# A change to a kernel

A Trainium2 kernel in raw Bass. Each change is traced through the code before it is run; then its result is given, and at the end why.

## The kernel

This version passes the check below. Parts that the changes do not touch are left out, as marked.

~~~python
import concourse.bass as bass
from concourse import mybir
from contextlib import ExitStack
def adaln_ffn_kernel(nc: bass.Bass, x, cond, fside, w0, b0, w1, b1, w2, b2, mixw, mixb, ffa, ffb, ffr,
                     convw, ctxw, wmain, lora_a, lora_b, gw1, gb1, gamma, beta, gw2, gb2, out):
    fp32 = mybir.dt.float32
    fp32r = mybir.dt.float32r
    ALU = mybir.AluOpType
    ACT = mybir.ActivationFunctionType
    AXX = mybir.AxisListType.X
    P = 128
    NB, C, H = x.shape
    K0 = mixw.shape[0]
    E0, R0 = ffa.shape[0], ffa.shape[1]
    ER0 = E0 * R0
    UC = ER0 + E0
    SCALE0 = 16.0 / float(R0) ** 0.5
    E1, R1 = lora_a.shape[0], lora_a.shape[2]
# ... lines 19 to 24 stand in the diff
    ALPHA = 1.0 / R1
    EPS = 1e-05
    BT = P // C
    NT = 4
    NS = NB // (BT * NT)
    Q = 4
    M = H // Q
    HC = H // P
    SH = 3
    ST = NT * H
# ... lines 35 to 37 left out
    with ctx:
        def sb(name, shape, dt=fp32):
            return ctx.enter_context(nc.sbuf_tensor(name, shape, dt))
        def sem(name):
            return ctx.enter_context(nc.semaphore(name))
        def row(v, axis, n):
            v = v.unsqueeze(axis)
            shape = list(v.shape)
            shape[axis] = n
            return v.broadcast_to(shape)
        def wait(eng, s, value):
            if not isinstance(value, int) or value > 0:
                eng.wait_ge(s, value)
        y_all = sb("y_all", [P, NS * ST])
# ... lines 52 to 59 stand in the diff
        o1 = [sb(f"o1_{i}", [P, Q, BT, C]) for i in range(2)]
        o1h = [sb(f"o1h{i}", [P, Q, P], fp32r) for i in range(2)]
        o1l = [sb(f"o1l{i}", [P, Q, P], fp32r) for i in range(2)]
# ... lines 63 to 67 left out
        b_hi = sb("b_hi", [P, H], fp32r)
        b_lo = sb("b_lo", [P, H], fp32r)
        ga = sb("ga", [P, Q, GC])
        cw = sb("cw", [P, SH, Q, C])
        lb_hi = sb("lb_hi", [P, H], fp32r)
        lb_lo = sb("lb_lo", [P, H], fp32r)
        gw2bd = sb("gw2bd", [P, NT, E1])
# ... lines 75 to 82 left out
        hs = sb("hs", [P, NT, G1])
        ha = sb("ha", [P, NT, G1])
        hb = sb("hb", [P, NT, G1])
        hr = sb("hr", [P, NT, G1])
        hT = sb("hT", [P, P])
        gb1_b = sb("gb1_b", [P, G1])
        gamma_b = sb("gamma_b", [P, G1])
        beta_b = sb("beta_b", [P, G1])
        gb2_b = sb("gb2_b", [P, E1])
        repmask = sb("repmask", [P, BT])
        upper = sb("upper", [P, E1, E1])
        sel0 = sb("sel0", [P, E0])
        sel1 = sb("sel1", [P, 2, E1])
        mhalf = sb("mhalf", [P, NT])
        small = sb("small", [P, 24, NT])
        sc0 = sb("sc0", [P, 8, NT, E0])
        pair0 = sb("pair0", [P, 2, NT, E0, E0])
# ... lines 100 to 106 stand in the diff
        at = [2 * ST]
        def early(parts, shape):
            n = 1
            for d in shape:
                n *= d
            a = y_all[0:parts, at[0]:at[0] + n]
            at[0] += n
            assert at[0] <= NS * ST
            if len(shape) == 1:
                return a
            names = "abcd"[:len(shape)]
            return a.rearrange(f"p ({' '.join(names)}) -> p {' '.join(names)}",
                               **{k: d for k, d in zip(names[1:], shape[1:])})
        wn = early(P, [HC, H])
# ... lines 121 to 154 left out
        ps_t = pb("ps_t")
        ps_v = pb("ps_v")
        ps_d = [pb("ps_d0"), pb("ps_d1")]
        ps_c = pb("ps_c")
        ps_g = pb("ps_g")
# ... lines 160 to 163 left out
        s_ld = {n: sem(f"ld_{n}") for n in ("cond", "w0", "w1", "w2", "b0", "b1", "b2", "side", "aw", "mixw", "mixb", "bn", "w", "gate", "ctx", "conv",
                                            "lora", "lora_a", "rows")}
# ... lines 166 to 169 left out
        names = ("condT", "pm", "h1", "ctxT", "b", "h2", "gw1", "att", "ctx", "rs", "attT", "mix0", "mix1")
        s_sp = {n: sem(f"setup_ps_{n}") for n in names}
        s_ss = {n: sem(f"setup_sb_{n}") for n in names}
        s_wps, s_whi, s_wlo = sem("w_ps"), sem("w_hi"), sem("w_lo")
        s_mps, s_msa, s_msd = sem("mix_ps"), sem("mix_copied_act"), sem("mix_copied_dve")
# ... lines 175 to 180 stand in the diff
        s_up, s_u = sem("u_ps"), sem("u_copied")
        s_bd, s_vb = sem("mixbd_ready"), sem("vbias_ready")
        s_vp, s_v = sem("v_ps"), sem("v_ready")
        s_df0, s_ex0 = sem("gate0_shifted"), sem("gate0_exp")
        s_c0 = sem("gate0_chain")
        s_gm, s_gtp, s_gt = sem("gm_ready"), sem("gmT_ps"), sem("gmT_copied")
        s_dp, s_x1 = sem("delta_ps"), sem("x1_ready")
        s_xpd, s_xpa, s_xph = sem("xp_dve"), sem("xp_act"), sem("xp_first_half")
# ... lines 189 to 195 stand in the diff
        s_rp, s_r = sem("router_ps"), sem("router_read")
        s_df1, s_ex1 = sem("gate1_shifted"), sem("gate1_exp")
# ... lines 198 to 202 left out
        s_lp, s_yo = sem("lora_ps"), [sem(f"out_ready{i}") for i in range(NT)]
        s_out = [[sem(f"out_stored{i}_{t}") for t in range(NT)] for i in range(2)]
# ... lines 205 to 212 stand in the diff
        ps_w = [ps_a[0], ps_a[1], ps_d[0], ps_d[1]]
        MG = C // 4
        GWC = NT * UC
        ps_m = [ps_c, ps_g, ps_d[0], ps_d[1]]
        def chain(eng, s, base):
            n = [0]
            def link(ins, now=True):
                n[0] += 1
                ins.then_inc(s, 1)
                if now:
                    eng.wait_ge(s, base + n[0])
            return link, n
        def shifted(i, u, into, first=0, tiles=NT):
            b, q = i // Q, i % Q
            return (into[C * q:C * q + C, b, first:first + tiles, 1:M + 1],
                    y_all[C * b:C * b + C, bass.ds(u * ST + first * H, tiles * H)]
# ... lines 229 to 234 stand in the diff
            with eng.Fori(1, NS // 2 - 1) as k:
                step(k * 2, 0, k)
# ... lines 237 to 239 left out
        def has(s, ahead):
            return not isinstance(s, int) or 0 <= s + ahead < NS
        def at_step(s, n):
            return isinstance(s, int) and s == n
        def upto(count, most):
            return min(count, most) if isinstance(count, int) else count
        block = ctx.enter_context(nc.Block())
        @block.sync
        def _(sp):
# ... lines 249 to 255 left out
            sp.dma_start(mbn, row(mixb, 1, BT)).then_inc(s_ld["mixb"], 16)
# ... lines 257 to 263 left out
            sp.dma_start(gw1n, gw1).then_inc(s_ld["gate"], 16)
            sp.dma_start(gw2n, row(gw2, 1, NT)).then_inc(s_ld["gate"], 16)
# ... lines 266 to 268 left out
            for e in range(E1):
                sp.dma_start(ga[:, :, G1 + e * R1:G1 + (e + 1) * R1],
                             lora_a[e].rearrange("(m q) r -> m q r", q=Q)).then_inc(s_ld["lora_a"], 16)
            wait(sp, s_cbias, 16)
            sp.dma_start(bias[0][:, :, :, :].rearrange("p t b c -> p (t b c)"),
                         cbias[0:NT * P].partition_broadcast(P)).then_inc(s_bias[0], 16)
            def step(s, par, k):
                if has(s, 0) and has(s, 2):
                    wait(sp, s_x1, s * NT + NT)
                    sp.dma_start(xs[par][:, :, :],
                                 x_v[bass.ds(s + 2, 1)].rearrange("s p t h -> p (s t) h")).then_inc(s_x[par], 16)
                if has(s, 0) and has(s, 1):
                    wait(sp, s_o1, s * NT)
# ... lines 282 to 295 left out
        def _(pool):
# ... lines 297 to 300 left out
            pool.memset(upper[:, :, :], 1.0).then_inc(s_id, 1)
# ... lines 302 to 313 left out
            pool.affine_select(out=upper[:, :, :], in_=upper[:, :, :], compare_op=ALU.is_gt, fill=0.0, base=0,
                               pattern=[[-1, E1], [1, E1]], channel_multiplier=0).then_inc(s_const, 1)
# ... lines 316 to 330 left out
            pool.memset(gw2bd[:, :, :], 0.0).then_inc(s_zero, 1)
            def mixing(u):
                wait(pool, s_vp, u)
                pool.tensor_tensor(
                    mixbd[:, :, :, :],
                    mix_all[:, :, bass.ds(u * (NT * BT), NT * BT)].rearrange("p o (t r) -> p t r o", r=BT),
                    row(row(repmask[:, :], 1, NT), 3, C), ALU.mult).then_inc(s_bd, 1)
                if isinstance(u, int) and u == 0:
                    pool.wait_ge(s_ss["rs"], 1)
                wait(pool, s_v, u)
                pool.tensor_tensor(vb[:, :, :], row(mixbias[:, bass.ds(u * NT, NT)], 2, UC),
                                   row(rs[:, :], 1, NT), ALU.mult).then_inc(s_vb, 1)
            def rstd(u):
                pool.wait_ge(s_var, u + 1)
                pool.tensor_tensor(small[:, 16, :], small[:, 15, :], mhalf[:, :], ALU.pow).then_inc(s_rstd, 1)
            pool.wait_ge(s_ld["bn"], 16 * E0)
            pool.tensor_copy(bn2, row(bn, 2, 2)).then_inc(s_bn, 1)
            for d, src in ((gb1_b, gb1), (gamma_b, gamma), (beta_b, beta), (gb2_b, gb2)):
# ... lines 349 to 351 left out
            pool.wait_ge(s_msd, MG // 2)
            pool.wait_ge(s_mbsb, 1)
# ... lines 354 to 369 stand in the diff
                wait(pool, s_ltp, u - 1)
                pool.tensor_tensor(
                    ltw[buffer].rearrange("p (t e r) -> p t e r", t=NT, e=E1),
                    tmp_all[:, bass.ds(u * (NT * ER1), NT * ER1)].rearrange("p (t e r) -> p t e r", t=NT, e=E1),
                    row(wst_all[:, bass.ds(u * NT, NT), 0, :], 3, R1), ALU.mult).then_inc(s_lt, 1)
            def split(s, par, k):
                if has(s, 2):
                    weigh(s + 2, par)
                if has(s, 0) and has(s, 1):
                    pool.wait_ge(s_lth, s + 2)
                    wait(pool, s_lp, s * NT)
                    pool.tensor_tensor(lt_lo[1 - par][:, :], lt[1 - par][:, :], lt_hi[1 - par][:, :].bitcast(fp32),
                                       ALU.subtract).then_inc(s_ltl, 1)
            steps(pool, split, -1, NS - 1)
        @block.scalar
        def _(act):
            act.dma_start(b0c, b0.rearrange("(p a) -> p a", a=1)).then_inc(s_ld["b0"], 16)
            act.dma_start(b1c, b1.rearrange("(p a) -> p a", a=1)).then_inc(s_ld["b1"], 16)
            def x_transposed(u, tiles=range(NT)):
                for t in tiles:
                    act.wait_ge(s_xtp, u * NT + t + 1)
                    if t == 0:
                        wait(act, s_up, u)
                    nc.scalar.activation(xT[:, t, :, :].rearrange("p c m -> p (c m)"), ps_a[t % 2][:, :],
                                         ACT.Copy).then_inc(s_xt, 1)
            def u_out(u):
                act.wait_ge(s_up, u + 1)
                wait(act, s_vp, u)
                nc.scalar.activation(u_sb[:, :, :].rearrange("p t c -> p (t c)"), ps_a[0][:, 0:NT * UC],
                                     ACT.Copy).then_inc(s_u, 1)
# ... lines 400 to 404 left out
            nc.scalar.activation(h1, ps_t[:, 0:P], ACT.Gelu, bias=b0c).then_inc(s_ss["h1"], 1)
            act.wait_ge(s_sp["h2"], 1)
            act.wait_ge(s_ld["b1"], 16)
            nc.scalar.activation(h2, ps_t[:, 0:P], ACT.Gelu, bias=b1c).then_inc(s_ss["h2"], 1)
            act.wait_ge(s_attd, 1)
            nc.scalar.activation(atte, att, ACT.Exp).then_inc(s_atte, 1)
            x_transposed(0, (0, 1))
            act.wait_ge(s_sp["mix0"], 1)
            nc.scalar.activation(mixn[:, 0:C // 2, :, :],
                                 row(ps_d[0][:, :].rearrange("p (o i) -> p o i", i=C), 2, BT), ACT.Copy)\
              .then_inc(s_ss["mix0"], 1)
            for g in range(0, MG, 2):
                act.wait_ge(s_mps, g + 1)
                nc.scalar.activation(mix_all[:, 4 * g:4 * g + 4, :].rearrange("p o b -> p (o b)"),
                                     ps_m[g % 4][:, :], ACT.Copy).then_inc(s_msa, 1)
                if g == 2:
                    x_transposed(0, (2, 3))
            u_out(0)
            x_transposed(1, (0, 1))
            gate0_exp(0)
            x_transposed(1, (2, 3))
            act.wait_ge(s_ss["ctx"], 1)
# ... lines 427 to 433 stand in the diff
                def o_hi(t):
                    act.wait_ge(s_o1, s * NT + t + 1)
                    wait(act, s_mp, s * NT + max(t - 1, 0))
# ... lines 437 to 447 stand in the diff
                        to, source = shifted(i, s + 1, xp[1 - par], first, tiles)
                        last = nc.scalar.activation(to, source, ACT.Copy)
                    return last
                def gm_out():
                    act.wait_ge(s_gtp, s + 2)
                    wait(act, s_dp, (s + 1) * NT)
                    nc.scalar.activation(gmT[:, :], ps_t[:, :], ACT.Copy).then_inc(s_gt, 1)
                def gate1_exp():
                    act.wait_ge(s_df1, s)
                    nc.scalar.activation(sc1[:, 2, :, :], sc1[:, 1, :, :], ACT.Exp).then_inc(s_ex1, 1)
                if at_step(s, -1):
                    gm_out()
                    u_out(1)
                    act.wait_ge(s_x1, 2)
# ... lines 462 to 467 stand in the diff
                if at_step(s, 0):
                    w_hi(2)
# ... lines 470 to 476 stand in the diff
                else:
                    if has(s, 1):
# ... lines 479 to 491 stand in the diff
                    act.wait_ge(s_x1, (s + 1) * NT + NT)
                    wait(act, s_cp, s * NT)
                    copies(3, 8)
                if has(s, 0):
# ... lines 496 to 503 stand in the diff
                    u_out(s + 2)
                if at_step(s, NS - 1):
                    ga_out(2)
                    o_hi(2)
                    ga_out(3)
                    o_hi(3)
                    return
                if has(s, 0):
                    o_hi(2)
# ... lines 513 to 523 stand in the diff
                if has(s, 1):
                    act.wait_ge(s_ltp, s + 2)
                    wait(act, s_lp, s * NT)
                    wait(act, s_ltl, s - 1)
                    last = nc.scalar.activation(lt_hi[1 - par][:, :], ps_a[1 - par][:, :], ACT.Copy)
                    if has(s, 0):
                        last = nc.scalar.activation(lt[1 - par][:, :], ps_a[1 - par][:, :], ACT.Copy)
# ... lines 531 to 533 left out
        def _(dve):
            link, n = chain(dve, s_sd, 0)
            V = nc.vector
            qm = "p (m q) -> p q m"
            mq = "p (q m) -> p q m"
            def gates0(u):
# ... lines 540 to 542 left out
                V.tensor_tensor(v[:, :, :], ps_v[:, 0:NT * UC].rearrange("p (t c) -> p t c", t=NT), vb[:, :, :],
                                ALU.add).then_inc(s_v, 1)
                dve.wait_ge(s_v, u + 1)
                lg = v[:, :, ER0:UC]
                link(V.reduce_max(small[:, 0, :], lg, AXX))
                V.tensor_tensor(sc0[:, 0, :, :], lg, row(small[:, 0, :], 2, E0), ALU.subtract).then_inc(s_df0, 1)
# ... lines 549 to 563 left out
                wait(dve, s_gtp, u)
                link(V.tensor_copy(gms[:, :, 0, :].bitcast(fp32r), gm[:, :, :]))
                V.tensor_tensor(gms[:, :, 1, :], gm[:, :, :], gms[:, :, 0, :], ALU.subtract).then_inc(s_gm, 1)
# ... lines 567 to 570 left out
            V.tensor_copy(condT, ps_c[:, 0:P]).then_inc(s_ss["condT"], 1)
# ... lines 572 to 575 left out
            V.tensor_scalar(att, att, sm[:, 0:1], None, ALU.subtract).then_inc(s_attd, 1)
# ... lines 577 to 579 left out
            V.tensor_scalar(att, atte, sm[:, 2:3], None, ALU.mult).then_inc(s_ss["att"], 1)
            dve.wait_ge(s_sp["attT"], 1)
            V.tensor_copy(attT, ps_v[0:K0, 0:P]).then_inc(s_ss["attT"], 1)
# ... lines 583 to 593 left out
            V.tensor_copy(pm[:, :, :].rearrange("p c u -> p (c u)"), ps_c[:, 0:HC * UC]).then_inc(s_ss["pm"], 1)
            dve.wait_ge(s_sp["mix1"], 1)
            V.tensor_copy(mixn[:, C // 2:C, :, :], row(ps_d[1][:, :].rearrange("p (o i) -> p o i", i=C), 2, BT))\
             .then_inc(s_ss["mix1"], 1)
# ... lines 598 to 606 left out
            dve.wait_ge(s_sp["gw1"], 1)
# ... lines 608 to 610 left out
            V.tensor_copy(ga[:, :, 0:G1], ps_v[:, GWC:GWC + Q * G1].rearrange("p (q g) -> p q g", q=Q))\
             .then_inc(s_ss["gw1"], 1)
            dve.wait_ge(s_sp["b"], 1)
            link(V.tensor_copy(b_hi[:, :].rearrange(mq, q=Q), ps_t[:, :].rearrange(qm, q=Q)))
            V.tensor_tensor(b_lo[:, :].rearrange(mq, q=Q), ps_t[:, :].rearrange(qm, q=Q),
                            b_hi[:, :].bitcast(fp32).rearrange(mq, q=Q), ALU.subtract).then_inc(s_ss["b"], 1)
            dve.wait_ge(s_ld["lora"], 16)
            link(V.tensor_copy(lb_hi[:, :].rearrange(mq, q=Q), lbn.rearrange(qm, q=Q)))
            V.tensor_tensor(lb_lo[:, :].rearrange(mq, q=Q), lbn.rearrange(qm, q=Q),
                            lb_hi[:, :].bitcast(fp32).rearrange(mq, q=Q), ALU.subtract).then_inc(s_lb, 1)
            dve.wait_ge(s_sp["rs"], 1)
            V.tensor_copy(rs[:, :], ps_c[:, 0:UC]).then_inc(s_ss["rs"], 1)
            dve.wait_ge(s_sp["ctxT"], 1)
            V.tensor_copy(ctxT, ps_g[:, 0:C]).then_inc(s_ss["ctxT"], 1)
            gates0(0)
            dve.wait_ge(s_sp["ctx"], 1)
            dve.wait_ge(s_ld["side"], 16)
# ... lines 628 to 653 stand in the diff
                    chosen.then_inc(s_cnt, 1)
                    dve.wait_ge(s_cnt, 1)
                else:
                    link(chosen)
                    link(V.reduce_sum(cnt1[:, :, :], oh[:, :, :, :].rearrange("p t c e -> p c e t"), AXX), False)
                dve.wait_ge(s_ex1, u + 1)
                link(V.tensor_tensor(exs1[:, :, :, :], row(sc1[:, 2], 2, 2), oh[:, :, :, :], ALU.mult))
                if not at_step(u, NS - 1):
                    link(V.tensor_tensor(cnt[:, :, :], cnt[:, :, :], cnt1[:, :, :], ALU.add), False)
                exf = exs1[:, :, :, :].rearrange("p t c e -> p t (c e)")
                link(V.reduce_sum(small[:, 5, :], exf, AXX))
                link(V.reciprocal(small[:, 6, :], small[:, 5, :]))
                link(V.scalar_tensor_tensor(
# ... lines 667 to 676 stand in the diff
                    V.tensor_tensor(o1[t % 2][:, :, :, :].rearrange("m p b o -> m b p o"),
                                    ps_c[:, :].rearrange("m (b p o) -> m b p o", b=BT, p=Q),
                                    row(bias[par][:, t, :, :], 2, Q), ALU.add).then_inc(s_o1, 1)
                def x1_out(t):
                    dve.wait_ge(s_dp, (s + 1) * NT + t + 1)
                    V.tensor_tensor(y_all[:, bass.ds((s + 1) * ST + t * H, H)].rearrange("p (q m) -> p q m", q=Q),
                                    ps_d[t % 2][:, :].rearrange("p (q m) -> p q m", q=Q),
                                    xs[1 - par][:, t, :].rearrange("p (m q) -> p q m", q=Q), ALU.add)\
                     .then_inc(s_x1, 1)
                def copies(n, base, first=0, tiles=NT):
                    for i in range(base, base + n):
                        to, source = shifted(i, s + 1, xp[1 - par], first, tiles)
                        last = V.tensor_scalar(to, source, 1.0, None, ALU.mult)
                    return last
                if at_step(s, -1):
# ... lines 692 to 695 left out
                    x1_out(2)
                    x1_out(3)
# ... lines 698 to 712 stand in the diff
                if has(s, 1):
                    for t in range(NT):
                        x1_out(t)
                    if at_step(s, 0):
                        for i in range(EARLY_DVE):
                            to, source = shifted(i, 0, xp[0], NT // 2, NT // 2)
                            last = V.tensor_scalar(to, source, 1.0, None, ALU.mult)
                        last.then_inc(s_xpd, 1)
                    dve.wait_ge(s_x1, (s + 1) * NT + NT)
                    wait(dve, s_cp, s * NT)
                    copies(2, 0)
                if has(s, 0) and has(s, 1) and not at_step(s, 0):
# ... lines 725 to 727 left out
                if has(s, 0) and has(s, 1):
                    y_out(s, 0)
# ... lines 730 to 733 left out
                if has(s, 1):
                    copies(3, 5).then_inc(s_xpd, 1)
                    y_out(s, 1)
                if has(s, 2):
                    gates0(s + 2)
# ... lines 739 to 763 stand in the diff
            link(V.tensor_scalar(allowed[:, :, :], ps_g[:, 0:2 * E1].rearrange("p (c e) -> p c e", c=2),
                                 float(CAPACITY), None, ALU.is_le))
            def allow(first, last):
                part = wst_all[:, first * NT:last * NT]
                link(V.tensor_tensor(part, part, row(allowed[:, :, :], 1, (last - first) * NT), ALU.mult))
                return V.tensor_tensor(part[:, :, 0, :], part[:, :, 0, :], part[:, :, 1, :], ALU.add)
            link(allow(0, 1))
            V.tensor_tensor(ltw[0].rearrange("p (t e r) -> p t e r", t=NT, e=E1),
                            tmp_all[:, 0:NT * ER1].rearrange("p (t e r) -> p t e r", t=NT, e=E1),
                            row(wst_all[:, 0:NT, 0, :], 3, R1), ALU.mult).then_inc(s_lt, 1)
            allow(1, 2).then_inc(s_w, 1)
            allow(2, NS).then_inc(s_w, 1)
            y_out(NS - 1, 2)
            y_out(NS - 1, 3)
            dve.wait_ge(s_lth, 1)
            V.tensor_tensor(lt_lo[0][:, :], ps_a[0][:, :], lt_hi[0][:, :].bitcast(fp32), ALU.subtract)\
             .then_inc(s_ltf, 1)
            dve.wait_ge(s_y, NS * NT)
            def finish(s, par, k):
                if has(s, 0):
                    for t in range(NT):
                        dve.wait_ge(s_lp, s * NT + t + 1)
                        wait(dve, s_out[par][t], k * 16)
                        V.tensor_tensor(yo[par][t].rearrange(qm, q=Q), ps_l[t][:, :].rearrange(mq, q=Q),
                                        y_all[:, bass.ds(s * ST + t * H, H)].rearrange(mq, q=Q),
                                        ALU.add).then_inc(s_yo[t], 1)
            steps(dve, finish, 0, NS - 1)
        @block.tensor
        def _(pe):
            T = nc.tensor
            idp = ident[:, :]
# ... lines 795 to 809 left out
            def mix(u):
                pe.wait_ge(s_u, u + 1)
                pe.wait_ge(s_bd, u + 1)
                wait(pe, s_v, u)
                wait(pe, s_r, u - 2)
                for t in range(NT):
                    last = T.matmul(ps_v[:, t * UC:(t + 1) * UC],
# ... lines 817 to 819 left out
            def main(u, t, phases=range(Q)):
                if phases[0] == 0:
                    pe.wait_ge(s_o1l, u * NT + t + 1)
                    if t < 2 and has(u, 1):
# ... lines 824 to 833 stand in the diff
            pe.wait_ge(s_ld["cond"], 16)
            T.transpose(ps_c[:, 0:P], condn, idp).then_inc(s_sp["condT"], 1)
            pe.wait_ge(s_ld["w0"], 16)
            pe.wait_ge(s_ss["condT"], 1)
            T.matmul(ps_t[:, 0:P], w0n, condT, start=True, stop=True).then_inc(s_sp["h1"], 1)
            pe.wait_ge(s_ld["w1"], 16)
            pe.wait_ge(s_ss["h1"], 1)
            T.matmul(ps_t[:, 0:P], w1n, h1, start=True, stop=True).then_inc(s_sp["h2"], 1)
            pe.wait_ge(s_ld["w2"], 16)
            pe.wait_ge(s_ss["h2"], 1)
            T.matmul(ps_t[:, 0:K0], h2, w2n, start=True, stop=True).then_inc(s_sp["att"], 1)
# ... lines 845 to 847 left out
            pe.wait_ge(s_ss["att"], 1)
            T.transpose(ps_v[0:K0, 0:P], att, idp).then_inc(s_sp["attT"], 1)
# ... lines 850 to 853 left out
            pe.wait_ge(s_ss["attT"], 1)
# ... lines 855 to 865 left out
            for g in range(MG):
                if g < 4:
                    pe.wait_ge(s_ss[("pm", "condT", "mix0", "mix1")[g]], 1)
# ... lines 869 to 872 left out
                pe.wait_ge(s_ss["mix0" if g < MG // 2 else "mix1"], 1)
# ... lines 874 to 887 left out
            T.transpose(ps_v[:, GWC + Q * G1:GWC + Q * G1 + E1], gw2n.rearrange("e t c -> e (t c)"),
                        ident[0:E1, 0:E1]).then_inc(s_sp["gw1"], 1)
# ... lines 890 to 896 left out
            T.transpose(ps_g[:, 0:C], ctxn, ident[0:C, 0:C]).then_inc(s_sp["ctxT"], 1)
            pe.wait_ge(s_ss["gw1"], 1)
            mix(0)
            pe.wait_ge(s_ss["ctxT"], 1)
            T.matmul(ps_g[:, 0:C], condT, ctxT, start=True, stop=True).then_inc(s_sp["ctx"], 1)
# ... lines 902 to 908 left out
            def step(s, par, k):
                def conv(t):
                    if t == 0 and at_step(s, 0):
                        pe.wait_ge(s_xph, 2)
                    elif t == (2 if at_step(s, 0) else 0):
                        pe.wait_ge(s_xpd, s + 1)
                        pe.wait_ge(s_xpa, s + 1)
                    wait(pe, s_o1, s * NT + t)
                    for b in range(BT):
                        for j in range(SH):
                            last = T.matmul(ps_c[:, b * P:(b + 1) * P], xp[par][:, b, t, j:j + M],
                                            cw[:, j, :, :].rearrange("p q o -> p (q o)"),
                                            start=(j == 0), stop=(j == SH - 1))
                    last.then_inc(s_cp, 1)
# ... lines 923 to 928 stand in the diff
                    last.then_inc(s_gp, 1)
                def delta(t):
                    if t < 2:
                        wait(pe, s_y, s * NT)
                        wait(pe, s_x1, s * NT + NT)
# ... lines 934 to 936 left out
                    T.matmul(ps_d[t % 2][:, :], lhs, b_hi[:, :], start=True, stop=False)
                    T.matmul(ps_d[t % 2][:, :], lhs, b_lo[:, :], start=False, stop=True).then_inc(s_dp, 1)
                def x_transposed(t):
                    if t == 0:
                        pe.wait_ge(s_x[par], 16 * (k + 2))
                        pe.wait_ge(s_u, s + 2)
                    wait(pe, s_xt, (s + 2) * NT + max(t - 1, 0))
                    t1(s + 2, xs[par], t)
                ahead = has(s, 0) and has(s, 2)
                def w_transposed(q):
# ... lines 947 to 953 left out
                    for c in range(HC):
                        last = T.transpose(ps_w[q][:, c * P:(c + 1) * P],
                                           wn[:, c, :].rearrange("p (m q) -> p q m", q=Q)[:, q, :], idp)
                    last.then_inc(s_wps, 1)
                def gm_transposed():
                    pe.wait_ge(s_gm, s + 2)
                    wait(pe, s_ht, s - 1)
                    for t in range(NT):
                        last = T.transpose(ps_t[:, t * P:(t + 1) * P],
                                           gms[:, t, :, :].rearrange("p a c -> p (a c)"), idp)
                    last.then_inc(s_gtp, 1)
                if at_step(s, 0):
                    pe.wait_ge(s_cw, 1)
                    pe.wait_ge(s_zero, 4)
# ... lines 968 to 975 stand in the diff
                    gm_transposed()
                    x_transposed(1)
                    x_transposed(2)
                    pe.wait_ge(s_gt, 2)
                    pe.wait_ge(s_wlo, Q)
                    delta(0)
                    delta(1)
                    x_transposed(3)
                    delta(2)
                    delta(3)
# ... lines 986 to 1003 stand in the diff
                        pe.wait_ge(s_gt, s + 2)
                        delta(0)
# ... lines 1006 to 1018 stand in the diff
                        delta(2)
                    if ahead:
                        x_transposed(2)
                    if has(s, 1):
# ... lines 1023 to 1030 stand in the diff
                    main(s, 0, (0, 1))
                    gates(1)
                    conv(2)
                    main(s, 0, (2,))
                    gates(2)
                    conv(3)
                    main(s, 0, (3,))
                    gates(3)
                    main(s, 1)
                    main(s, 2, (0, 1, 2))
# ... lines 1041 to 1047 stand in the diff
                    conv(2)
                    main(s, 1)
                if has(s, 2):
                    mix(s + 2)
                if at_step(s, -1):
# ... lines 1053 to 1063 stand in the diff
            pe.wait_ge(s_cnt, 1)
            for t in range(NT):
                last = T.matmul(ps_g[:, 0:2 * E1], ones[:, :], oh[:, t, :, :].rearrange("p c e -> p (c e)"),
                                start=False, stop=(t == NT - 1))
            last.then_inc(s_cntp, 1)
            main(NS - 1, 3, (2, 3))
            pe.wait_ge(s_lb, 1)
            def lora(s, par, k):
                def weighted_transposed():
                    pe.wait_ge(s_lt, s + 2)
                    wait(pe, s_lth, s)
                    for t in range(NT):
                        last = T.transpose(ps_a[1 - par][:, t * P:(t + 1) * P],
                                           ltw[1 - par][:, t * P:(t + 1) * P], idp)
                    last.then_inc(s_ltp, 1)
                def high(t):
                    wait(pe, s_yo[t], s)
# ... lines 1081 to 1086 left out
                if at_step(s, 0):
# ... lines 1088 to 1094 left out
                    pe.wait_ge(s_y, NS * NT)
# ... lines 1096 to 1111 left out
def kernel(**inputs):
# ... lines 1113 to 1122 left out
    shape = _np.shape(inputs['x'])
# ... lines 1124 to 1127 left out
~~~

## The check

Each version is built for the chip and then run in the instruction-level simulator with its race detector on. The run must end, and the outputs must be finite and agree with the reference within bounds. A version can fail by a data race, a semaphore race, a deadlock, NaN or inf, wrong values, a read of memory that it has not written, or a refusal by the build. The simulator fills memory that was never written with NaN and refuses most reads of bytes that still belong to an earlier tile.

## Change 1, to the kernel above

~~~diff
--- before.py
+++ after.py
@@ -19,6 +19,7 @@
     ER1 = E1 * R1
     G1 = gw1.shape[0]
     GC = G1 + ER1
+    MC = (x.shape[2] + GC) // 2
     TAPS = convw.shape[2]
     CG = convw.shape[1]
     CAPACITY = int(3.0 * NB * C / E1)
@@ -52,8 +53,8 @@
         tmp_all = sb("tmp_all", [P, NS * NT * ER1])
         wst_all = sb("wst_all", [P, NS * NT, 2, E1])
         mix_all = sb("mix_all", [P, C, NB])
-        wt_hi = sb("wt_hi", [P, Q, H], fp32r)
-        wt_lo = sb("wt_lo", [P, Q, H], fp32r)
+        wt_hi = sb("wt_hi", [P, Q, H + GC], fp32r)
+        wt_lo = sb("wt_lo", [P, Q, H + GC], fp32r)
         xs = [sb(f"xs{i}", [P, NT, H]) for i in range(2)]
         xT = sb("xT", [P, NT, HC, P])
         xp = [sb(f"xp{i}", [P, BT, NT, M + 2]) for i in range(2)]
@@ -100,7 +101,7 @@
         sc1 = sb("sc1", [P, 6, NT, E1])
         oh = sb("oh", [P, NT, 2, E1])
         exs1 = sb("exs1", [P, NT, 2, E1])
-        pair1 = sb("pair1", [P, 2, NT, E1, E1])
+        pair1 = sb("pair1", [P, NT, E1, E1])
         cnt = sb("cnt", [P, 2, E1])
         cnt1 = sb("cnt1", [P, 2, E1])
         allowed = sb("allowed", [P, 2, E1])
@@ -175,6 +176,7 @@
         s_mbps, s_mbsb = sem("mixbias_ps"), sem("mixbias_sb")
         s_cw, s_bn = sem("convw_ready"), sem("b_doubled")
         s_lb = sem("lora_b_split")
+        s_gah, s_gal = sem("ga_hi"), sem("ga_lo")
         s_sc, s_sd = sem("setup_chain_act"), sem("setup_chain_dve")
         s_attd, s_atte = sem("att_shifted"), sem("att_exp")
         s_xtp, s_xt = sem("xT_ps"), sem("xT_copied")
@@ -189,7 +191,7 @@
         s_cp, s_o1 = sem("conv_ps"), sem("o1_ready")
         s_o1h, s_o1l = sem("o1_hi"), sem("o1_lo")
         s_gp, s_g = sem("ga_ps"), sem("ga_copied")
-        s_mp, s_y = sem("main_ps"), sem("y_ready")
+        s_ma, s_mp, s_y = sem("main_first_half_ps"), sem("main_ps"), sem("y_ready")
         s_c1 = sem("norm_chain")
         s_var, s_rstd = sem("var_ready"), sem("rstd_ready")
         s_h, s_htp, s_ht = sem("hidden_ready"), sem("hT_ps"), sem("hT_copied")
@@ -205,8 +207,8 @@
         s_ltf = sem("first_weightedT_lo")
         ltw = [xs[0][:, i, :] for i in range(2)]
         lt = [xs[1][:, i, :] for i in range(2)]
-        lt_hi = [wt_hi[:, i, :] for i in range(2)]
-        lt_lo = [wt_lo[:, i, :] for i in range(2)]
+        lt_hi = [wt_hi[:, i, 0:H] for i in range(2)]
+        lt_lo = [wt_lo[:, i, 0:H] for i in range(2)]
         yo = [[xT[:, t, :, :].rearrange("p c m -> p (c m)") for t in range(NT)],
               [xp[0][:, :, :, :].rearrange("p b t m -> p (b t m)")[:, t * H:(t + 1) * H] for t in range(NT)]]
         ps_l = [ps_c, ps_g, ps_d[0], ps_d[1]]
@@ -229,6 +231,7 @@
                     .rearrange("p (t q m) -> p t q m", t=tiles, q=Q)[:, :, q, :])
         EARLY_DVE = 10
         N_C0, N_C1, N_C2 = 13, 8, 13
+        N_C1A = 6
         def steps(eng, step, first, last):
             for s in range(first, 2):
                 step(s, s % 2, s // 2)
@@ -354,16 +357,20 @@
             mixing(0)
             mixing(1)
             def step(s, par, k):
+                if has(s, -1):
+                    rstd(s - 1)
                 if has(s, 2):
                     mixing(s + 2)
+                if at_step(s, 0):
+                    pool.wait_ge(s_gah, 1)
+                    pool.tensor_tensor(wt_lo[:, :, H:H + GC], ga[:, :, :], wt_hi[:, :, H:H + GC].bitcast(fp32),
+                                       ALU.subtract).then_inc(s_gal, 1)
                 for t in range(NT):
                     if at_step(s, NS - 1) and t == NT - 1:
                         rstd(s)
                     pool.wait_ge(s_o1h, s * NT + t + 1)
                     pool.tensor_tensor(o1l[t % 2][:, :, :], o1[t % 2][:, :, :, :].rearrange("p q b c -> p q (b c)"),
                                        o1h[t % 2][:, :, :].bitcast(fp32), ALU.subtract).then_inc(s_o1l, 1)
-                if not at_step(s, NS - 1):
-                    rstd(s)
             steps(pool, step, 0, NS - 1)
             def weigh(u, buffer):
                 pool.wait_ge(s_w, 1 if at_step(u, 1) else 2)
@@ -427,7 +434,7 @@
             act.dma_start(cbias.rearrange("(b c) -> b c", c=C), ctxb).then_inc(s_cbias, 16)
             def w_hi(q):
                 act.wait_ge(s_wps, q + 1)
-                nc.scalar.activation(wt_hi[:, q, :].rearrange("p (q m) -> p q m", q=Q),
+                nc.scalar.activation(wt_hi[:, q, 0:H].rearrange("p (q m) -> p q m", q=Q),
                                      ps_w[q][:, :].rearrange("p (m q) -> p q m", q=Q),
                                      ACT.Copy).then_inc(s_whi, 1)
             def step(s, par, k):
@@ -437,11 +444,16 @@
                     nc.scalar.activation(o1h[t % 2][:, :, :], o1[t % 2][:, :, :, :].rearrange("p q b c -> p q (b c)"),
                                          ACT.Copy).then_inc(s_o1h, 1)
                 def ga_out(t):
-                    act.wait_ge(s_gp, s * NT + t + 1)
+                    if at_step(s, NS - 1):
+                        act.wait_ge(s_gp, t + 1)
+                        at = 0
+                    else:
+                        act.wait_ge(s_mp, s * NT + t + 1)
+                        at = H - MC
                     if t == 0:
                         wait(act, s_h, s)
-                    nc.scalar.activation(hs[:, t, :], ps_g[:, 0:G1], ACT.Copy)
-                    nc.scalar.activation(tmp_all[:, bass.ds((s * NT + t) * ER1, ER1)], ps_g[:, G1:GC],
+                    nc.scalar.activation(hs[:, t, :], ps_g[:, at:at + G1], ACT.Copy)
+                    nc.scalar.activation(tmp_all[:, bass.ds((s * NT + t) * ER1, ER1)], ps_g[:, at + G1:at + GC],
                                          ACT.Copy).then_inc(s_g, 1)
                 def copies(n, base, first=0, tiles=NT):
                     for i in range(base, base + n):
@@ -462,6 +474,9 @@
                     copies(BT * Q - EARLY_DVE, EARLY_DVE, 0, NT // 2).then_inc(s_xph, 1)
                     w_hi(0)
                     w_hi(1)
+                    act.wait_ge(s_ss["gw1"], 1)
+                    act.wait_ge(s_ld["lora_a"], 16 * E1)
+                    nc.scalar.activation(wt_hi[:, :, H:H + GC], ga[:, :, :], ACT.Copy).then_inc(s_gah, 1)
                     act.wait_ge(s_x1, NT)
                     copies(BT * Q - EARLY_DVE, EARLY_DVE, NT // 2, NT // 2).then_inc(s_xpa, 1)
                     return
@@ -470,7 +485,6 @@
                     w_hi(3)
                     o_hi(0)
                     gate0_exp(1)
-                    ga_out(0)
                     x_transposed(2, (0,))
                     gm_out()
                     x_transposed(2, (1, 2, 3))
@@ -479,13 +493,14 @@
                         gm_out()
                     if has(s, 0):
                         o_hi(0)
+                    if at_step(s, NS - 1):
                         ga_out(0)
+                    if has(s, 2):
+                        x_transposed(s + 2)
                     if has(s, -1):
                         act.wait_ge(s_htp, s)
                         wait(act, s_rp, s - 1)
                         nc.scalar.activation(hT[:, :], ps_t[:, 0:P], ACT.Copy).then_inc(s_ht, 1)
-                    if has(s, 2):
-                        x_transposed(s + 2)
                 if has(s, -1) and not has(s, 1):
                     gate1_exp()
                 if has(s, 1):
@@ -496,8 +511,10 @@
                     o_hi(1)
                 if has(s, 1):
                     copies(3, 11)
-                if has(s, 0):
+                if at_step(s, NS - 1):
                     ga_out(1)
+                elif has(s, 0):
+                    ga_out(0)
                 if has(s, -1) and has(s, 1):
                     gate1_exp()
                 if has(s, 2):
@@ -513,11 +530,12 @@
                 if has(s, 1):
                     copies(2, 14).then_inc(s_xpa, 1)
                 if has(s, 0):
-                    ga_out(2)
+                    ga_out(1)
                 if has(s, 2):
                     gate0_exp(s + 2)
                 if has(s, 0):
                     o_hi(3)
+                    ga_out(2)
                     ga_out(3)
             steps(act, step, -1, NS)
             def split(s, par, k):
@@ -628,26 +646,34 @@
             V.tensor_tensor(ctxb, ps_g[:, 0:C], fsb, ALU.add).then_inc(s_ss["ctx"], 1)
             dve.wait_ge(s_ld["rows"], 16 * 4)
             def y_out(u, t):
-                dve.wait_ge(s_mp, u * NT + t + 1)
-                yt = y_all[:, bass.ds(u * ST + t * H, H)]
-                V.tensor_tensor(yt, ps_d[t % 2][:, :], yt, ALU.add).then_inc(s_y, 1)
+                if at_step(u, NS - 1):
+                    dve.wait_ge(s_mp, u * NT + t + 1)
+                    yt = y_all[:, bass.ds(u * ST + t * H, H)]
+                    V.tensor_tensor(yt, ps_d[t % 2][:, :], yt, ALU.add).then_inc(s_y, 1)
+                else:
+                    dve.wait_ge(s_ma, u * NT + t + 1)
+                    yt = y_all[:, bass.ds(u * ST + t * H, MC)]
+                    V.tensor_tensor(yt, ps_d[t % 2][:, 0:MC], yt, ALU.add)
+                    dve.wait_ge(s_mp, u * NT + t + 1)
+                    yt = y_all[:, bass.ds(u * ST + t * H + MC, H - MC)]
+                    V.tensor_tensor(yt, ps_g[:, 0:H - MC], yt, ALU.add).then_inc(s_y, 1)
             def w_lo(q):
                 dve.wait_ge(s_whi, q + 1)
-                V.tensor_tensor(wt_lo[:, q, :].rearrange(mq, q=Q), ps_w[q][:, :].rearrange(qm, q=Q),
-                                wt_hi[:, q, :].bitcast(fp32).rearrange(mq, q=Q), ALU.subtract).then_inc(s_wlo, 1)
+                V.tensor_tensor(wt_lo[:, q, 0:H].rearrange(mq, q=Q), ps_w[q][:, :].rearrange(qm, q=Q),
+                                wt_hi[:, q, 0:H].bitcast(fp32).rearrange(mq, q=Q), ALU.subtract).then_inc(s_wlo, 1)
             def choices(u):
                 link, n = chain(dve, s_c2, u * N_C2)
                 dve.wait_ge(s_rp, u + 1)
                 V.tensor_tensor(sc1[:, 0], ps_v[:, 0:NT * E1].rearrange("p (t e) -> p t e", t=NT),
                                 row(gb2_b[:, :], 1, NT), ALU.add).then_inc(s_r, 1)
                 dve.wait_ge(s_r, u + 1)
-                link(V.tensor_tensor(pair1[:, 0], row(sc1[:, 0], 2, E1), row(sc1[:, 0], 3, E1), ALU.is_gt), False)
+                link(V.tensor_tensor(pair1[:, :, :, :], row(sc1[:, 0], 2, E1), row(sc1[:, 0], 3, E1), ALU.is_gt), False)
                 link(V.reduce_max(small[:, 4, :], sc1[:, 0], AXX))
-                link(V.tensor_tensor(pair1[:, 1], pair1[:, 0], row(upper[:, :, :], 1, NT), ALU.mult), False)
+                link(V.tensor_tensor(pair1[:, :, :, :], pair1[:, :, :, :], row(upper[:, :, :], 1, NT), ALU.mult), False)
                 V.tensor_tensor(sc1[:, 1], sc1[:, 0], row(small[:, 4, :], 2, E1), ALU.subtract).then_inc(s_df1, 1)
                 dve.wait_ge(s_c2, u * N_C2 + n[0])
-                link(V.reduce_sum(sc1[:, 3], pair1[:, 1], AXX), False)
-                link(V.reduce_sum(sc1[:, 4], pair1[:, 1].rearrange("p t e j -> p t j e"), AXX))
+                link(V.reduce_sum(sc1[:, 3], pair1[:, :, :, :], AXX), False)
+                link(V.reduce_sum(sc1[:, 4], pair1[:, :, :, :].rearrange("p t e j -> p t j e"), AXX))
                 link(V.tensor_tensor(sc1[:, 5], sc1[:, 3], sc1[:, 4], ALU.subtract))
                 chosen = V.tensor_tensor(oh[:, :, :, :], row(sc1[:, 5], 2, 2), row(sel1[:, :, :], 1, NT), ALU.is_equal)
                 if at_step(u, NS - 1):
@@ -667,10 +693,33 @@
                     out=wst_all[:, bass.ds(u * NT, NT), :, :].rearrange("p t c e -> p t (c e)"), in0=exf,
                     scalar=ALPHA, in1=row(small[:, 6, :], 2, 2 * E1), op0=ALU.mult, op1=ALU.mult))
                 assert at_step(u, NS - 1) or n[0] == N_C2, n[0]
+            def norm_first(u):
+                link, n = chain(dve, s_c1, u * N_C1)
+                dve.wait_ge(s_g, u * NT + NT)
+                link(V.tensor_tensor(ha[:, :, :], hs[:, :, :], row(gb1_b[:, :], 1, NT), ALU.add))
+                link(V.reduce_sum(small[:, 12, :], ha[:, :, :], AXX))
+                link(V.scalar_tensor_tensor(out=hb[:, :, :], in0=row(small[:, 12, :], 2, G1), scalar=-1.0 / G1,
+                                            in1=ha[:, :, :], op0=ALU.mult, op1=ALU.add))
+                link(V.tensor_tensor(ha[:, :, :], hb[:, :, :], hb[:, :, :], ALU.mult))
+                link(V.reduce_sum(small[:, 14, :], ha[:, :, :], AXX))
+                V.tensor_scalar(small[:, 15, :], small[:, 14, :], 1.0 / G1, EPS, ALU.mult, ALU.add)\
+                 .then_inc(s_var, 1)
+                link(V.tensor_tensor(ha[:, :, :], hb[:, :, :], row(gamma_b[:, :], 1, NT), ALU.mult), False)
+                assert n[0] == N_C1A, n[0]
+            def norm_last(u):
+                link, n = chain(dve, s_c1, u * N_C1 + N_C1A)
+                dve.wait_ge(s_c1, u * N_C1 + N_C1A)
+                dve.wait_ge(s_rstd, u + 1)
+                link(V.tensor_tensor(hb[:, :, :], ha[:, :, :], row(small[:, 16, :], 2, G1), ALU.mult))
+                link(V.tensor_tensor(ha[:, :, :], hb[:, :, :], row(beta_b[:, :], 1, NT), ALU.add))
+                wait(dve, s_htp, u)
+                V.tensor_scalar(hr[:, :, :], ha[:, :, :], 0.0, None, ALU.max).then_inc(s_h, 1)
+                assert n[0] == N_C1 - N_C1A, n[0]
             def step(s, par, k):
                 def o_out(t):
                     dve.wait_ge(s_cp, s * NT + t + 1)
-                    wait(dve, s_gp, s * NT + max(t - 1, 0))
+                    if at_step(s, NS - 1):
+                        wait(dve, s_gp, t - 1)
                     wait(dve, s_o1l, s * NT + max(t - 1, 0))
                     if t == 0:
                         dve.wait_ge(s_bias[par], 16 * (k + 1))
@@ -698,15 +747,18 @@
                     w_lo(0)
                     w_lo(1)
                     return
+                if has(s, -1) and has(s, 0):
+                    norm_first(s - 1)
                 if has(s, 0):
                     o_out(0)
+                if has(s, -1) and has(s, 0):
+                    norm_last(s - 1)
                 if at_step(s, 0):
                     gates0(1)
                     w_lo(2)
                     w_lo(3)
                     o_out(1)
                 if at_step(s, NS - 1):
-                    y_out(s - 1, 3)
                     o_out(1)
                 if has(s, -1) and not has(s, 1):
                     choices(s - 1)
@@ -739,25 +791,12 @@
                 if has(s, 0):
                     o_out(3)
                     y_out(s, 2 if has(s, 1) else 0)
-                    link, n = chain(dve, s_c1, s * N_C1)
-                    dve.wait_ge(s_g, s * NT + NT)
-                    link(V.tensor_tensor(ha[:, :, :], hs[:, :, :], row(gb1_b[:, :], 1, NT), ALU.add))
-                    link(V.reduce_sum(small[:, 12, :], ha[:, :, :], AXX))
-                    link(V.scalar_tensor_tensor(out=hb[:, :, :], in0=row(small[:, 12, :], 2, G1), scalar=-1.0 / G1,
-                                                in1=ha[:, :, :], op0=ALU.mult, op1=ALU.add))
-                    link(V.tensor_tensor(ha[:, :, :], hb[:, :, :], hb[:, :, :], ALU.mult))
-                    link(V.reduce_sum(small[:, 14, :], ha[:, :, :], AXX))
-                    V.tensor_scalar(small[:, 15, :], small[:, 14, :], 1.0 / G1, EPS, ALU.mult, ALU.add)\
-                     .then_inc(s_var, 1)
-                    link(V.tensor_tensor(ha[:, :, :], hb[:, :, :], row(gamma_b[:, :], 1, NT), ALU.mult))
-                    if not at_step(s, NS - 2):
-                        y_out(s, 3 if has(s, 1) else 1)
-                    dve.wait_ge(s_rstd, s + 1)
-                    link(V.tensor_tensor(hb[:, :, :], ha[:, :, :], row(small[:, 16, :], 2, G1), ALU.mult))
-                    link(V.tensor_tensor(ha[:, :, :], hb[:, :, :], row(beta_b[:, :], 1, NT), ALU.add))
-                    wait(dve, s_htp, s)
-                    V.tensor_scalar(hr[:, :, :], ha[:, :, :], 0.0, None, ALU.max).then_inc(s_h, 1)
-                    assert n[0] == N_C1, n[0]
+                    if has(s, 1):
+                        y_out(s, 3)
+                    else:
+                        norm_first(s)
+                        y_out(s, 1)
+                        norm_last(s)
             steps(dve, step, -1, NS)
             link, n = chain(dve, s_c3, 0)
             dve.wait_ge(s_cntp, 1)
@@ -824,10 +863,21 @@
                         pe.wait_ge(s_x1, (u + 1) * NT + 3 + t)
                     else:
                         wait(pe, s_y, u * NT + t - 1)
-                for q in phases:
-                    for n, (a, w) in enumerate(((o1h, wt_hi), (o1h, wt_lo), (o1l, wt_hi))):
-                        last = T.matmul(ps_d[t % 2][:, :], a[t % 2][:, q, :], w[:, q, :],
-                                        start=(q == 0 and n == 0), stop=(q == Q - 1 and n == 2))
+                def product(bank, first, columns):
+                    for q in phases:
+                        for n, (a, w) in enumerate(((o1h, wt_hi), (o1h, wt_lo), (o1l, wt_hi))):
+                            last = T.matmul(bank[:, 0:columns], a[t % 2][:, q, :], w[:, q, first:first + columns],
+                                            start=(q == 0 and n == 0), stop=(q == Q - 1 and n == 2))
+                    return last
+                if at_step(u, NS - 1):
+                    last = product(ps_d[t % 2], 0, H)
+                else:
+                    if at_step(u, 0) and t == 0:
+                        pe.wait_ge(s_gal, 1)
+                    product(ps_d[t % 2], 0, MC).then_inc(s_ma, 1)
+                    wait(pe, s_y, u * NT + t)
+                    wait(pe, s_g, u * NT + t)
+                    last = product(ps_g, MC, MC)
                 if phases[-1] == Q - 1:
                     last.then_inc(s_mp, 1)
             pe.wait_ge(s_const, 1)
@@ -923,6 +973,7 @@
                 def gates(t):
                     pe.wait_ge(s_o1, s * NT + t + 1)
                     wait(pe, s_g, s * NT + t)
+                    wait(pe, s_y, s * NT)
                     for q in range(Q):
                         last = T.matmul(ps_g[:, 0:GC], o1[t % 2][:, q, :, :].rearrange("p b c -> p (b c)"),
                                         ga[:, q, :], start=(q == 0), stop=(q == Q - 1))
@@ -968,8 +1019,6 @@
                     conv(0)
                     w_transposed(2)
                     w_transposed(3)
-                    pe.wait_ge(s_ld["lora_a"], 16 * E1)
-                    gates(0)
                     conv(1)
                     pe.wait_ge(s_wlo, 2)
                     x_transposed(0)
@@ -986,18 +1035,12 @@
                 else:
                     if has(s, 0):
                         conv(0)
-                    if at_step(s, NS - 1):
-                        main(s - 1, 3, (2, 3))
                     if has(s, 1):
                         gm_transposed()
                     if ahead:
                         x_transposed(0)
-                    if has(s, 0):
+                    if at_step(s, NS - 1):
                         gates(0)
-                    if has(s, -1):
-                        pe.wait_ge(s_h, s)
-                        pe.wait_ge(s_gt, upto(s + 2, NS))
-                        T.transpose(ps_t[:, 0:P], hr[:, :, :].rearrange("p t g -> p (t g)"), idp).then_inc(s_htp, 1)
                     if at_step(s, -1):
                         u_products(1, (2,))
                     if has(s, 1):
@@ -1006,13 +1049,6 @@
                         delta(1)
                     if at_step(s, -1):
                         u_products(1, (3,))
-                    if at_step(s, NS):
-                        main(NS - 1, 2, (3,))
-                    if has(s, -1):
-                        pe.wait_ge(s_ht, s)
-                        pe.wait_ge(s_v, upto(s + 2, NS))
-                        T.matmul(ps_v[:, 0:NT * E1], hT[:, :], gw2bd[:, :, :].rearrange("p t e -> p (t e)"),
-                                 start=True, stop=True).then_inc(s_rp, 1)
                     if ahead:
                         x_transposed(1)
                     if has(s, 1):
@@ -1023,8 +1059,19 @@
                         delta(3)
                     if ahead:
                         x_transposed(3)
+                    if has(s, -1):
+                        pe.wait_ge(s_h, s)
+                        pe.wait_ge(s_gt, upto(s + 2, NS))
+                        T.transpose(ps_t[:, 0:P], hr[:, :, :].rearrange("p t g -> p (t g)"), idp).then_inc(s_htp, 1)
                     if has(s, 0):
                         conv(1)
+                    if at_step(s, NS):
+                        main(NS - 1, 2, (3,))
+                    if has(s, -1):
+                        pe.wait_ge(s_ht, s)
+                        pe.wait_ge(s_v, upto(s + 2, NS))
+                        T.matmul(ps_v[:, 0:NT * E1], hT[:, :], gw2bd[:, :, :].rearrange("p t e -> p (t e)"),
+                                 start=True, stop=True).then_inc(s_rp, 1)
                 if at_step(s, NS):
                     main(NS - 1, 3, (0, 1))
                 if at_step(s, NS - 1):
@@ -1041,7 +1088,6 @@
                     return
                 if has(s, 0):
                     main(s, 0)
-                    gates(1)
                 if ahead:
                     u_products(s + 2)
                 if has(s, 0):
@@ -1053,11 +1099,9 @@
                     w_transposed(0)
                     w_transposed(1)
                 if has(s, 0):
-                    gates(2)
                     conv(3)
                     main(s, 2)
-                    gates(3)
-                    main(s, 3, (0, 1) if at_step(s, NS - 2) else range(Q))
+                    main(s, 3)
             steps(pe, step, -1, NS)
             pe.wait_ge(s_c2, (NS - 1) * N_C2)
             T.matmul(ps_g[:, 0:2 * E1], ones[:, :], cnt[:, :, :].rearrange("p c e -> p (c e)"), start=True, stop=False)
~~~

### Trace

1. Hunks in order.
   - MC = (H + GC)//2 is added. `wt_hi`/`wt_lo` rows grow to H + GC, `pair1` loses a dimension, and `s_gah`, `s_gal`, `s_ma` are new.
   - `lt_hi`/`lt_lo` are cut to 0:H. N_C1A = 6.
   - Pool: `rstd(s - 1)` moves to the step start, and the `wt_lo` tail is written at step 0.
   - ACT: `wt_hi` tail copy; `ga_out` reads `ps_g` at H - MC after `s_mp`; calls are reordered.
   - DVE: `y_out` has two halves (`ps_d`, `ps_g`); `choices` works in place; the norm is split; `o_out` drops its `s_gp` wait except at NS-1.
   - PE: `main` makes two products; `gates` runs only at NS-1; the router transpose and matmul move later; `main(s, 3)` is whole.

2. Shapes. M must be P for the `o1` layout, so H = 512. NT*G1 = 128 gives G1 = 32, and NT*ER1 = 512 in `ltw` gives ER1 = 128. GC = 160, MC = 336, H - MC = 176. The second product takes weight columns 336..671 into `ps_g[:, 0:336]`: 0..175 are y columns 336..511, and 176..335 are the 160 `ga` columns. `at = H - MC` = 176 matches. Both outputs fit one 2 KiB bank, and each group starts with `start` at q=0, n=0 and is the only open group in its bank.

3. Space. Two rows grow by 4*160*4 = 2560 bytes each, and `pair1` shrinks by NT*E1*E1*4. NS is not printed, so no total can be formed.

4. Who writes the weight tail? ACT at s=-1 waits `s_ss["gw1"]` and `16 * E1` on `lora_a`, copies `ga` to fp32r and increments `s_gah`. Pool waits 1, subtracts in SBUF and increments `s_gal`. `main(0, 0)` has `pe.wait_ge(s_gal, 1)` before its first product. The later fp32 `gates` read of `ga` is ordered through the same path, which replaces PE's removed `lora_a` wait. SP issues those DMAs before its `s_cbias` wait, so no cycle appears.

5. `pair1` in place. `is_gt` is linked without a wait of its own, but the linked `reduce_max` waits for count 2. The in-place multiply follows, and `dve.wait_ge(s_c2, u * N_C2 + n[0])` covers it at count 3 before both sums. The number of links is unchanged.

6. Norm counts. `norm_first` has add, sum, stt, square, sum, gamma = 6 links; `norm_last` has 2; N_C1 = 8. For u=0, `norm_last` waits 6, then 7 and 8; u=1 starts at 8. Pool's `rstd(0)` comes at step 1 and waits `s_var` 1, set before `o_out(0)`. At NS-1 Pool runs `rstd(NS-2)` first and `rstd(NS-1)` before o1l tile 3. DVE's `norm_first(NS-1)` needs `s_g` from gates(3), which PE issues before main tile 3. No cycle.

7. Buffer reuse. `o_out(2)` waits `s_o1l` s*4+1, which follows `s_o1h`, so `o1[0]` is free. At NS-1 the extra `s_gp` waits are t-1: none, none, 1, 2, which fits gates(0) and gates(1). `o_hi(2)` waits `s_mp` s*4+1, incremented only after the second product, so `o1h`/`o1l` are free.

8. PSUM reuse in a middle step. main(t) waits `s_y` and `s_g` at s*4+t before writing `ps_g`, so both readers of tile t-1 are done. `ps_d` is guarded by `s_x1` for t<2 and by `s_y` s*4+t-1 after that. The first `y_out` half has no increment. The Trainium skill states that VectorE's queue is strict FIFO, and the `s_y` increment sits on the later instruction of that queue.

9. Deadlock, middle step.
   - PE: conv(0), gm, deltas and x transposes, hr transpose, conv(1), router, main(0), u products, conv(2), main(1), mix, conv(3), main(2), main(3).
   - main(1) needs `y_out(s, 0)` and `ga_out(0)`; ACT reaches the latter after `o_hi(1)` and x1 copies, all fed by earlier PE work.
   - main(2) needs `ga_out(1)`, which comes after `u_out(s + 2)` and `o_hi(2)`; their producers precede it.
   - main(3) needs `ga_out(2)` after `o_hi(3)`, fed by `o_out(3)`, `gates0(s + 2)` and `gate0_exp`, whose mix precedes main(2). Closed.
   - ACT's hT copy now follows `x_transposed(s + 2)`, as PE's hr transpose follows its four x transposes. DVE lines 725 to 727 and 730 to 733 are left out.

10. Ends. At step 0 `ga_out(0)` comes through the `elif`, after main(0,0). At NS-1 gates(0) waits `s_y` (NS-1)*4, met by `y_out(s, 3)` of NS-2. `s_gp` then counts 1..4 against `t + 1`. ACT's `ga_out(0)` waits `s_h` NS-1 from `norm_last(NS-2)`, which needs only conv(0) of this step. At NS, PE's wait on `s_h` covers the last `ps_g` readers before the count matmul.

11. Do two engines touch `ps_g` together? After one `s_mp` increment ACT reads columns 176..335 and DVE reads 0..175, with nothing between them. The Trainium skill's PSUM page says that a ScalarE read with a VectorE read of one bank and quadrant collides on the chip, disjoint columns included. No printed line closes this as a chip hazard. As memory accesses they are two reads of disjoint bytes with no write, so neither can change the other's value in an ordinary race analysis. Whether the check's detector counts a read pair as a bank conflict is not shown.

12. Values. In the steps before NS-1 the gate columns now come from hi*hi + hi*lo + lo*hi, dropping only lo*lo, the same scheme that `main` uses. Near-tied expert choices could flip, but the dropped term is tiny.

13. Weighing. Counts, reuse waits and the queue orders close where printed. The riskiest new access is the shared `ps_g` bank. Its writer is closed by `wait(pe, s_y, u * NT + t)` and `wait(pe, s_g, u * NT + t)`; its two concurrent readers stay open as a bank conflict (B), possible only if the detector pairs reads. No other fault was found, so a pass is forecast with that reservation.

Verdict before the run: it passes the check (chance of passing: 64 in 100).

### Result

The version failed with a data race.

~~~text
PsumBankConflict: PSUM bank conflict (core 0): Activation READ(ps_g) and the earlier DVE READ(ps_g) both use PSUM bank 7, partitions 0-31, and nothing orders them: the earlier instruction is DVE instruction #120 and engine Activation is only synchronized with DVE instructions through #103.
Prior Instruction I-1366 : DVE TensorTensor wait:S[main_ps]>=1 out=[dt.float32@y_all_set+336:[[16384, 128], [1, 176]]] in=[dt.float32@ps_g_set:[[512, 128], [1, 176]], dt.float32@y_all_set+336:[[16384, 128], [1, 176]]] op=AluOpType.add  update:S[y_ready]++1
Current Instruction I-636 : ACT Activation wait:S[main_ps]>=1 out=[dt.float32@hs_set:[[128, 128], [1, 32]]] in=[dt.float32@ps_g_set+176:[[512, 128], [1, 32]], 0, 1, 0] func=ActivationFunctionType.Copy 
~~~

## Trying a fix

Step 11 found this: I-1366, DVE's `ps_g` columns 0..175, and I-636, ACT's columns 176..207 for `hs`, share bank 7 after the same `main_ps` count. The repair delays `y_out` until `s_g`.

~~~diff
--- before.py
+++ after.py
@@ -656,4 +656,5 @@
                     V.tensor_tensor(yt, ps_d[t % 2][:, 0:MC], yt, ALU.add)
                     dve.wait_ge(s_mp, u * NT + t + 1)
+                    dve.wait_ge(s_g, u * NT + t + 1)
                     yt = y_all[:, bass.ds(u * ST + t * H + MC, H - MC)]
                     V.tensor_tensor(yt, ps_g[:, 0:H - MC], yt, ALU.add).then_inc(s_y, 1)
~~~

`s_g` reaches `u * NT + t + 1` after both ACT reads of tile t, and `main` already makes PE wait for both readers before rewriting the bank. No new cycle appears: ACT's work before each `ga_out(t)` needs DVE work that precedes `y_out(t)`, likely including `o_out(1)`, `o_out(2)` and `choices` in left-out lines. No space or link count changes. The remaining risk is a second fault in the moved norm or router work, hidden by the first. Chance of passing: 80 in 100.

The patched version passed the check.

The run confirms that ordering the two `ps_g` reads is enough for the check; the patched version was not run on a chip. The added wait cures the fault and keeps the change, giving up the overlap of the reads. The wait stands before the second half of `y_out`, and the work behind it in DVE's queue waits with it.

## Why change 1 failed

The detector's rule goes by PSUM bank and partitions, not by address: two engines' reads of one bank on the same partitions need an order even where their columns are disjoint. The Trainium skill's PSUM page gives the chip's side: a ScalarE read that overlaps a VectorE read in one bank and quadrant raises `PSUM_COLLISION` and can return wrong data. This kernel on a chip: not run. Before the change, `ga_out` read `ps_g` and `y_out` read `ps_d`, so separate banks protected them.

The trace in hindsight. Step 11 found the exact pair and the skill's rule, then let it go. It argued that "neither can change the other's value in an ordinary race analysis" and that the detector's treatment "is not shown". The first argument sets aside the PSUM page, where colliding readers mostly get wrong data. The second was true of the text before the run, but it was no reason to expect a pass; the message shows that the detector does report two reads of one bank.

Step 13 repeated this as "possible only if the detector pairs reads". The printed code leaves the pair unordered: neither reader waits for the other's read of the same tile, starting with tile 0 of step 0. The bank conflict should have been the forecast.

Step 8 leaned on VectorE's strict FIFO queue to cover the first `y_out` half, which carries no increment. The patched version keeps those reads and their increments, so the check accepts them. The columns and counts in steps 2, 6 and 7 hold on a recount.

To carry over. When ScalarE and VectorE both access one PSUM bank in the same quadrant, reads included, check that one access is ordered after the other's completion. A shared wait on the matmul and disjoint columns do not order them.
